# A change to a kernel

A Trainium2 kernel in raw Bass. Each change is traced through the code before it is run; then its result is given, and at the end why.

## The inputs

From the reference program:

~~~python
kernel_name = 'mk_adaln_d1_jaxref_r4_999bcd'
_drawn_inputs = setup_inputs
def setup_inputs(seed: int=0):
    np.random.seed(seed)
    _w = jnp.asarray
    def _L0_attn_setup():
        import jax, jax.numpy as jnp
        import numpy as np
        E = 256
        H = 16
        D = E // H
        WIN = 64
        STRIDE = 128
        G = 1
        B = 2
        L = 4097
        key = jax.random.key(seed)
        ks = jax.random.split(key, 9)
        s = 0.02
        return {'hidden_states': jax.random.normal(ks[0], (B, L, E), jnp.float32), 'Wq': jax.random.normal(ks[1], (E, E), jnp.float32) * s, 'bq': jnp.zeros((E,), jnp.float32), 'Wk': jax.random.normal(ks[2], (E, E), jnp.float32) * s, 'bk': jnp.zeros((E,), jnp.float32), 'Wv': jax.random.normal(ks[3], (E, E), jnp.float32) * s, 'bv': jnp.zeros((E,), jnp.float32), 'Wo': jax.random.normal(ks[4], (E, E), jnp.float32) * s, 'bo': jnp.zeros((E,), jnp.float32)}
    _L0_attn_in = _L0_attn_setup()
    def _L0_ffn_setup():
        import jax, jax.numpy as jnp
        import numpy as np
        def _binarize(w):
            alpha = jax.lax.stop_gradient(jnp.mean(jnp.abs(w), axis=1, keepdims=True))
            bw = alpha * jnp.sign(w)
            return w + jax.lax.stop_gradient(bw - w)
        key = jax.random.key(seed)
        k1, k2, k3, k4, k5 = jax.random.split(key, 5)
        D, H = (256, 1024)
        x = jax.random.normal(k1, (64, 196, D), dtype=jnp.float32)
        w1 = jax.random.normal(k2, (H, D), dtype=jnp.float32) * 0.02
        b1 = jax.random.normal(k3, (H,), dtype=jnp.float32) * 0.02
        w2 = jax.random.normal(k4, (D, H), dtype=jnp.float32) * 0.02
        b2 = jax.random.normal(k5, (D,), dtype=jnp.float32) * 0.02
        return {'x': x, 'w1': w1, 'b1': b1, 'w2': w2, 'b2': b2}
    _L0_ffn_in = _L0_ffn_setup()
    _L0_c = _w((lambda *s: np.random.randn(*s).astype(np.float32) * 0.05)(8, 256))
    _L0_wmod = _w((lambda *s: np.random.randn(*s).astype(np.float32) * 0.05)(256, 6 * 256) * 256 ** (-0.5))
    _d = {'L0_attn_hidden_states': _L0_attn_in['hidden_states'], 'L0_attn_Wq': _L0_attn_in['Wq'], 'L0_attn_bq': _L0_attn_in['bq'], 'L0_attn_Wk': _L0_attn_in['Wk'], 'L0_attn_bk': _L0_attn_in['bk'], 'L0_attn_Wv': _L0_attn_in['Wv'], 'L0_attn_bv': _L0_attn_in['bv'], 'L0_attn_Wo': _L0_attn_in['Wo'], 'L0_attn_bo': _L0_attn_in['bo'], 'L0_ffn_w1': _L0_ffn_in['w1'], 'L0_ffn_b1': _L0_ffn_in['b1'], 'L0_ffn_w2': _L0_ffn_in['w2'], 'L0_ffn_b2': _L0_ffn_in['b2'], 'L0_c': _L0_c, 'L0_wmod': _L0_wmod}
    _x0 = _d['L0_attn_hidden_states']
    _d['L0_attn_hidden_states'] = jax.random.normal(jax.random.fold_in(jax.random.key(seed), 1), (8, 1024, 256), dtype=_x0.dtype)
    del _x0
    return _d
def setup_inputs(seed=0):
    import zlib
    import numpy as np
    out = dict(_drawn_inputs(seed))
    spreads = {'L0_attn_bq': (0.0, 0.8),
     'L0_attn_bk': (0.0, 0.8),
     'L0_attn_bv': (0.0, 0.8),
     'L0_attn_bo': (0.0, 0.331)}
    factors = {'L0_attn_Wq': 8.0,
     'L0_attn_Wk': 8.0,
     'L0_attn_Wv': 8.0,
     'L0_attn_Wo': 8.0,
     'L0_ffn_w1': 3.301,
     'L0_ffn_b1': 8.0,
     'L0_ffn_w2': 3.201,
     'L0_ffn_b2': 8.0}
    for name, (base, spread) in spreads.items():
        noise = np.random.default_rng([zlib.crc32(name.encode()), seed]).standard_normal(out[name].shape)
        drawn = base * np.exp(spread * noise) if base else spread * noise
        out[name] = jnp.asarray(drawn.astype(out[name].dtype))
    for name, factor in factors.items():
        out[name] = (out[name] * factor).astype(out[name].dtype)
    return out
~~~

## The kernel

This version passes the check below. Parts that the changes do not touch are left out, as marked.

~~~python
from contextlib import ExitStack
import concourse.bass as bass
from concourse import mybir
ALU = mybir.AluOpType
ACT = mybir.ActivationFunctionType
AX = mybir.AxisListType.X
F32 = mybir.dt.float32
F32R = mybir.dt.float32r
P = 128
NB = 8
L = 1024
E = 256
EC = E // P
H = 16
D = E // H
WIN = 64
QUARTERS = 4
PAD = P // QUARTERS
HALF = L // 2
F = 1024
FC = F // P
SLOTS = 4
SCALE = float(D) ** -0.5
EPS = 1e-5
DVE_BEFORE, DVE_FIRST, DVE_STEPS = 19, 12, 12
F_BEFORE, F_STEPS = 2, 6
SA, CA, SB, CB = range(4)
TOK = 512
# ... lines 29 to 35 stand in the diff
    return not isinstance(value, int) or value > 0
def known_below(value, limit):
    return not isinstance(value, int) or value < limit
def known_from(value, limit):
    return not isinstance(value, int) or value >= limit
def batches(engine, iteration):
# ... lines 42 to 47 left out
def ring_uses(it):
    if it < 0:
        return list(RING_FIRST)
    uses = [n for n in RING if 0 <= it + RING_LAG.get(n, 1) < NB]
    return uses + ["A2"] if it == NB - 1 else uses
def ring_use(name, b):
    it = b if name == "A2" else b - RING_LAG.get(name, 1)
    if isinstance(it, int):
        n = sum(len(ring_uses(k)) for k in range(-1, it)) + ring_uses(it).index(name)
        return n + 1, n % 2, n // 2 + 1
    n = RING.index(name)
    return (RING_BEFORE + len(RING) * (it - 1) + n + 1, n % 2,
            RING_BEFORE // 2 + len(RING) // 2 * (it - 1) + n // 2 + 1)
def adaln_block(nc, x, wq, bq, wk, bk, wv, bv, wo, bo, w1, w1t, b1, w2t, b2, ct, wmod, wkt, ident_in, hmask_in, out):
    x1 = nc.dram_tensor("x1_between", (NB, L, E), F32).ap()
    gates = nc.dram_tensor("gates_between", (NB, 2 * E), F32).ap()
    with ExitStack() as ctx:
        def sb(name, shape, dt=F32, stack=ctx):
            return stack.enter_context(nc.sbuf_tensor(name, shape, dt))
        def sem(name, stack=ctx):
            return stack.enter_context(nc.semaphore(name))
        ident = sb("ident", [P, P])
        modt = sb("modt", [P, 4, EC, NB])
        neg_half = sb("neg_half", [P, 4])
        x_pair = sb("x_pair", [P, 8, E])
        h_full = sb("h_full", [P, EC, L])
# ... lines 74 to 99 left out
def ffn_units(dram):
    return dram.rearrange("b (u t p) e -> (b u) p t e", p=P, t=TT)
def phase_a(nc, psum, ident, modt, neg_half, x_pair, h_full, first, ffn, x1_stored, x_in_loaded,
            x, wq, bq, wk, bk, wv, bv, wo, bo, w1, w1t, b1, w2t, b2, ct, wmod, wkt, ident_in, hmask_in, gates, x1):
    with ExitStack() as ctx:
        def sb(name, shape, dt=F32):
# ... lines 106 to 112 stand in the diff
        w_o = sb("w_o", [P, EC, E])
        w_hi = sb("w_hi", [P, 3, EC, E], F32R)
        w_lo = sb("w_lo", [P, 3, EC, E], F32R)
        bias_q = sb("bias_q", [P, EC])
        bias_k = sb("bias_k", [P, EC])
        bias_v = sb("bias_v", [P, EC])
        bias_o = sb("bias_o", [P, E])
        bias_w = sb("bias_w", [P, E])
        hmask = sb("hmask", [P, EC, H])
        head_half = sb("head_half", [P, 2])
        bias_kh = sb("bias_kh", [P, EC, 2])
        ones = sb("ones", [P, P])
        stacked = sb("stacked", [P, H])
# ... lines 126 to 137 left out
        h_hi = sb("h_hi", [P, EC, HALF], F32R)
        h_lo = sb("h_lo", [P, EC, HALF], F32R)
        q_full = sb("q_full", [P, EC, HALF])
        k_split = sb("k_split", [P, EC, 2, HALF])
        v_diag = sb("v_diag", [P, 2, 8, H // 2, 2 * D])
# ... lines 143 to 181 left out
        g_inv = sb("g_inv", [P, NB * H])
        g_prob_t = sb("g_prob_t", [P, 2, P])
        g_rows = sb("g_rows", [P, E])
        g_mix = sb("g_mix", [P, EC, NB, H])
        g_mod = sb("g_mod", [P, EC, NB * H])
        g_all = sb("g_all", [P, EC, NB * H])
        g_ctx = sb("g_ctx", [P, EC, NB])
        w_k = prob[:, 0, 0:EC * E].rearrange("p (c n) -> p c n", c=EC)
# ... lines 190 to 194 left out
        x_n_first = h_full[:, 0, :].rearrange("p (t e) -> p t e", e=E)
# ... lines 196 to 198 left out
        mixed = psum[6]
        small = psum[7]
        x_ln_loaded = [sem(f"x_ln_loaded{i}") for i in range(2)]
        x_win_loaded = [sem(f"x_win_loaded{i}") for i in range(2)]
        x_rest_loaded = sem("x_rest_loaded")
        gate_loaded = [sem(f"gate_loaded{i}") for i in range(2)]
# ... lines 205 to 211 stand in the diff
        g_again_loaded = sem("g_again_loaded")
        w_loaded = sem("w_loaded")
        signs_ready = sem("signs_ready")
        abs_ready = sem("abs_ready")
        gates_stored = sem("gates_stored")
        gates_ready = sem("gates_ready")
# ... lines 218 to 220 left out
        mod_rest_full = sem("mod_rest_full")
        gates_full = sem("gates_full")
        bias_full = sem("bias_full")
        weights_rounded = sem("weights_rounded")
        weights_ready = sem("weights_ready")
        masks_ready = sem("masks_ready")
        v_zeroed = sem("v_zeroed")
        constants_ready = sem("constants_ready")
        dve_step = sem("dve_step")
# ... lines 230 to 235 left out
        stage_free = [sem(f"stage_free{i}") for i in range(2)]
        h_lo_ready = sem("h_lo_ready")
# ... lines 238 to 282 left out
        def _(sp):
            def load_x_ln(b, half):
                for dram, tile in transfers(x[b], x_ln[:, 4 * half:4 * half + 4, :], half):
                    sp.dma_start(tile, dram).then_inc(x_ln_loaded[half], 16)
# ... lines 287 to 291 left out
            def load_gate(b, par):
                row = gates[b:b + 1, 0:E] if isinstance(b, int) else gates[bass.ds(b, 1), 0:E]
                sp.dma_start(gate_now[:, par, :], row.broadcast_to([P, E])).then_inc(gate_loaded[par], 16)
# ... lines 295 to 302 left out
            def load_ffn_weights():
# ... lines 304 to 310 left out
                ):
                    sp.dma_start(dst, src).then_inc(w_loaded, 16)
# ... lines 313 to 315 left out
            sp.dma_start(ident[:], ident_in).then_inc(ident_loaded, 16)
            load_x_ln(0, 1)
            sp.dma_start(g_x[:], x[:, 0, :]).then_inc(g_x_loaded, 16)
            sp.dma_start(wmod_sb[:, :, 2 * E:6 * E], wmod_cols[:, :, 2 * E:6 * E]).then_inc(mod_rest_loaded, 16)
            for half in range(2):
                sp.wait_ge(xn_ready[half], 1)
# ... lines 322 to 353 left out
            for half in range(2):
                sp.wait_ge(xn_ready[half], NB)
# ... lines 356 to 358 left out
        def _(pe):
# ... lines 360 to 367 left out
            def ring_bank(name, b):
                n, bank, nth = ring_use(name, b)
                if positive(nth - 1):
                    pe.wait_ge(stage_free[bank], nth - 1)
                return stage[bank]
            def taken(name, b):
                n, bank, nth = ring_use(name, b)
                pe.wait_ge(stage_free[bank], nth)
            def turn_x(b, par, half, c):
                bank = ring_bank(f"X{half}{c}", b)
                if c == 0:
                    pe.wait_ge(xn_ready[half], b + 1)
# ... lines 380 to 383 left out
            def project(b, name, which, c):
                bank = ring_bank(name, b)
                pe.wait_ge(h_lo_ready, 2 * b + 2)
                cols = slice(c * P, (c + 1) * P)
                exact(bank[:], [(w_hi[:, which, e, cols], w_lo[:, which, e, cols]) for e in range(EC)],
                      [(h_hi[:, e, :], h_lo[:, e, :]) for e in range(EC)]).then_inc(stage_full, 1)
# ... lines 390 to 397 left out
            def scores(b, m):
                n, c = pair(b, m), m // 2
                if m % 2 == 0:
                    if isinstance(b, int) and b == 0:
                        taken(f"K{c}", b)
                    taken(f"Q{c}", b)
                if positive(n):
                    pe.wait_ge(shifted, n)
                for p in range(4):
                    for j2 in range(2):
                        rows = slice(32 * (2 * (m % 2) + j2), 32 * (2 * (m % 2) + j2) + 32)
                        for par in range(2):
                            tok = slice(p * P + par * WIN, p * P + (par + 1) * WIN)
                            done = nc.tensor.matmul(score[j2][64 * par:64 * par + 64, p * P:(p + 1) * P],
                                                    q_full[rows, c, tok], k_split[rows, c, :, tok],
                                                    start=True, stop=True)
                done.then_inc(score_full, 1)
# ... lines 415 to 463 left out
            def global_hop(b):
# ... lines 465 to 467 left out
                nc.tensor.matmul(small[0:1, 0:P], g_max[:], ident[:], start=True, stop=True).then_inc(small_full, 1)
            def global_hop_back(b):
                pe.wait_ge(small_free, small_use(b, HOP))
                nc.tensor.matmul(small[:, P:P + 1], g_top[:], ones[0:1, 0:1], start=True, stop=True).then_inc(small_full, 1)
# ... lines 472 to 492 left out
            def modulations(blocks, loaded, full):
                pe.wait_ge(loaded, 16)
                for j, blk in blocks:
                    for c in range(EC):
                        col = (j * EC + c) * NB
                        for e in range(EC):
                            done = nc.tensor.matmul(turned[0][:, col:col + NB],
                                                    wmod_sb[:, e, blk * E + c * P:blk * E + (c + 1) * P],
                                                    c_s[:, e, :], start=e == 0, stop=e == EC - 1)
                done.then_inc(full, 1)
            def gate_products():
                for j, blk in enumerate((2, 5)):
                    for e in range(EC):
                        done = nc.tensor.matmul(turned[1][0:NB, j * E:(j + 1) * E], c_s[:, e, :],
                                                wmod_sb[:, e, blk * E:(blk + 1) * E], start=e == 0, stop=e == EC - 1)
                done.then_inc(gates_full, 1)
# ... lines 509 to 559 left out
            def iteration(b, par):
                cur, prev, nxt = known_below(b, NB), known_from(b, 1), known_below(b, NB - 1)
# ... lines 562 to 598 left out
                if cur:
                    global_flip(b)
                    mix(b, 0, par)
                if cur:
# ... lines 603 to 605 left out
                if nxt:
                    project(b + 1, "K1", WK, 1)
                    scores(b + 1, 0)
# ... lines 609 to 611 left out
                if nxt:
                    project(b + 1, "Q1", WQ, 1)
                    global_hop_back(b + 1)
                if last:
                    mean_w2()
                if last:
                    global_values()
            pe.wait_ge(silu_ready, 1)
            modulations(((SA, 0), (CA, 1)), mod_loaded, mod_full)
# ... lines 621 to 642 stand in the diff
            batches(pe, iteration)
        @block.scalar
        def _(act):
            def filled(name, b):
                n, bank, nth = ring_use(name, b)
                act.wait_ge(stage_full, n)
                return stage[bank], stage_free[bank]
            def modulate(b, par, half, c):
                bank, free = filled(f"X{half}{c}", b)
                act.wait_ge(mod_now_ready, b + 1)
                if half == 0 and positive(2 * b + c - 1):
                    act.wait_ge(h_lo_ready, 2 * b + c - 1)
                cols = slice(half * HALF, (half + 1) * HALF)
                shift, scale = mod_now[:, par, 0, c:c + 1], mod_now[:, par, 1, c:c + 1]
                if half == 0:
                    nc.scalar.activation(h_hi[:, c, :], bank[:], ACT.Identity, scale=scale, bias=shift)
                nc.scalar.activation(h_full[:, c, cols], bank[:], ACT.Identity, scale=scale,
                                     bias=shift).then_inc(free, 1)
            def take_keys(b, c):
                bank, free = filled(f"K{c}", b)
                for h2 in range(2):
                    done = nc.scalar.activation(k_split[:, c, h2, :], bank[:], ACT.Identity,
                                                scale=head_half[:, h2:h2 + 1], bias=bias_kh[:, c, h2:h2 + 1])
                done.then_inc(free, 1)
            def take_queries(b, c):
                bank, free = filled(f"Q{c}", b)
                nc.scalar.activation(q_full[:, c, :], bank[:], ACT.Identity, bias=bias_q[:, c:c + 1]).then_inc(free, 1)
            def take_values(b, par_b, two):
                bank, free = filled(f"V{two}", b)
                if isinstance(b, int) and b == 0:
                    act.wait_ge(v_zeroed, 1)
                for par in range(2):
                    src = bank[64 * par:64 * par + 64, :].rearrange("k (p j h d) -> k p j h d", p=2, j=H // 2, h=2)
                    for h2 in range(2):
                        dst = v_diag[64 * h2:64 * h2 + 64, par_b, 4 * two + par:4 * two + par + 3:2, :,
# ... lines 678 to 680 left out
            def take_inverse(b, c):
# ... lines 682 to 684 left out
                nc.scalar.copy(inv_t[:], bank[:]).then_inc(free, 1)
# ... lines 686 to 712 left out
            def iteration(b, par):
                cur, prev, nxt = known_below(b, NB), known_from(b, 1), known_below(b, NB - 1)
# ... lines 715 to 734 left out
                if nxt:
                    modulate(b + 1, 1 - par, 1, 0)
                    modulate(b + 1, 1 - par, 1, 1)
                if cur:
# ... lines 739 to 741 left out
                if cur:
# ... lines 743 to 749 left out
                if cur:
                    copy_turned(b, 2)
                if nxt:
                    take_keys(b + 1, 1)
                if cur:
                    exponentials(b, 3)
                if known_below(b, NB - 2):
# ... lines 757 to 789 stand in the diff
        @block.vector
        def _(dve):
            steps = {"at": 0}
            def step():
                steps["at"] = steps["at"] + 1
                return steps["at"]
            def filled(name, b):
                n, bank, nth = ring_use(name, b)
                dve.wait_ge(stage_full, n)
                return stage[bank], stage_free[bank]
            def shift_scores(b, m):
                n = pair(b, m)
                dve.wait_ge(score_full, n + 1)
                rows = [score[j2][:].rearrange("q (s k) -> q s k", k=WIN) for j2 in range(2)]
                for j2 in range(2):
                    done = nc.vector.reduce_max(row_max[:, j2, :], rows[j2], AX)
                done.then_inc(dve_step, 1)
                dve.wait_ge(dve_step, step())
                if positive(2 * n - 2):
                    dve.wait_ge(turned_full, 2 * n - 2)
                for j2 in range(2):
                    done = nc.vector.tensor_tensor(
                        prob[:, m % 2, j2 * 512:(j2 + 1) * 512].rearrange("q (s k) -> q s k", k=WIN), rows[j2],
                        row_max[:, j2, :].unsqueeze(2).broadcast_to([P, 8, WIN]), ALU.subtract)
                done.then_inc(shifted, 1)
            def invert_sums(b, m):
                c = m // 2
                dve.wait_ge(exp_done, pair(b, m) + 1)
                nc.vector.reduce_sum(row_sum[:, c, m % 2, :], prob[:, m % 2, :].rearrange("q (s k) -> q s k", k=WIN),
                                     AX).then_inc(dve_step, 1)
                dve.wait_ge(dve_step, step())
# ... lines 821 to 825 left out
            def statistics(b, half):
                tiles = 2 if half == 0 else 4
                dve.wait_ge(x_ln_loaded[half], 16 * tiles * (b + 1))
                if positive(b):
                    dve.wait_ge(xn_ready[half], b)
                for t in range(4 * half, 4 * half + 4):
                    done = nc.vector.bn_stats(stats[:, t, :], x_ln[:, t, :])
                done.then_inc(dve_step, 1)
                dve.wait_ge(dve_step, step())
                nc.vector.memset(var_eps[:, 4 * half:4 * half + 4], EPS)
                for t in range(4 * half, 4 * half + 4):
                    done = nc.vector.bn_aggr(mean_var[:, t, :], stats[:, t, :])
                done.then_inc(dve_step, 1)
                dve.wait_ge(dve_step, step())
                if half == 0:
                    nc.vector.tensor_scalar_mul(neg_mean[:], mean_var[:, 0:4, 0], -1.0)
                part = var_eps[:, 4 * half:4 * half + 4]
                nc.vector.tensor_tensor(part, part, mean_var[:, 4 * half:4 * half + 4, 1],
                                        ALU.add).then_inc(stats_ready, 1)
            def normalise(b, par, half):
                dve.wait_ge(rstd_ready, 2 * b + half + 1)
                if known_from(b, 2):
                    dve.wait_ge(small_full, small_use(b - 2, MIX))
                for t in range(4 * half, 4 * half + 4):
                    done = nc.vector.tensor_scalar(x_n[:, par, t, :], x_ln[:, t, :], mean_var[:, t, 0:1],
                                                   rstd[:, t:t + 1], ALU.subtract, ALU.mult)
                done.then_inc(xn_ready[half], 1)
            def pick_modulation(b, par):
                src = modt[:, SA:CA + 1, :, b:b + 1] if isinstance(b, int) else modt[:, SA:CA + 1, :, bass.ds(b, 1)]
                nc.vector.tensor_copy(mod_now[:, par, :, :],
                                      src.rearrange("p j c b -> p j (c b)")).then_inc(mod_now_ready, 1)
# ... lines 857 to 861 left out
            def take_context(b, par, c):
                n, bank, nth = ring_use(f"I{c}", b)
                dve.wait_ge(stage_free[bank], nth)
                dve.wait_ge(mix_done, 2 * b + c + 1)
                nc.vector.tensor_tensor(ctx_full[:, par, c, :], mixed[:], inv_t[:], ALU.mult).then_inc(ctx_done, 1)
            def gate_out(b, par, two):
# ... lines 868 to 870 left out
                nc.vector.tensor_tensor(attn_tmp[:, two, :].rearrange("p (t e) -> p t e", e=E),
                                        bank[:].rearrange("p (t e) -> p t e", e=E),
                                        gate_now[:, par, :].unsqueeze(1).broadcast_to([P, 2, E]), ALU.mult).then_inc(free, 1)
            def global_max(b):
                n, bank, nth = ring_use("G", b)
                dve.wait_ge(stage_free[bank], nth)
                nc.vector.reduce_max(g_max[:], g_score[:], AX).then_inc(g_max_ready, 1)
            def global_top(b):
                dve.wait_ge(small_full, small_use(b, HOP))
                by_head = small[0:1, 0:P].rearrange("a (t h) -> a h t", h=PAD)
                nc.vector.reduce_max(g_top[:].rearrange("a (r h) -> a r h", h=PAD),
                                     by_head.unsqueeze(1).broadcast_to([1, QUARTERS, PAD, QUARTERS]),
                                     AX).then_inc(small_free, 1)
# ... lines 884 to 894 left out
            def take_flip(b):
                bank, free = filled("F", b)
                at = slice(b, b + 1) if isinstance(b, int) else bass.ds(b, 1)
                nc.vector.tensor_copy(g_mix[:, :, at, :].rearrange("p c b h -> p c (b h)"),
                                      bank[:, 0:EC * H].rearrange("p (c h) -> p c h", c=EC)).then_inc(free, 1)
            def global_statistics():
                dve.wait_ge(g_x_loaded, 16)
                nc.vector.bn_stats(g_stats[:], g_x[:]).then_inc(dve_step, 1)
                dve.wait_ge(dve_step, step())
                nc.vector.bn_aggr(g_mean_var[:], g_stats[:]).then_inc(dve_step, 1)
                dve.wait_ge(dve_step, step())
                nc.vector.tensor_scalar_add(g_var_eps[:], g_mean_var[:, 1:2], EPS).then_inc(g_var_ready, 1)
            def normalise_tokens():
                dve.wait_ge(g_rstd_ready, 1)
                nc.vector.tensor_scalar(g_x_n[:], g_x[:], g_mean_var[:, 0:1], g_rstd[:], ALU.subtract,
                                        ALU.mult).then_inc(g_taken, 1)
            def modulate_tokens():
                dve.wait_ge(g_product, G_TURNED)
                turned_x = small[:, 0:EC * NB].rearrange("p (c b) -> p c b", c=EC)
                nc.vector.tensor_tensor(h_tok[:], turned_x, modt[:, CA, :, :], ALU.mult).then_inc(dve_step, 1)
                dve.wait_ge(dve_step, step())
                nc.vector.tensor_tensor(h_tok[:], h_tok[:], modt[:, SA, :, :], ALU.add).then_inc(g_taken, 1)
            def take_token_queries():
# ... lines 918 to 921 left out
                dve.wait_ge(dve_step, step())
# ... lines 923 to 927 left out
            def take_directions():
# ... lines 929 to 937 left out
                dve.wait_ge(dve_step, step())
            def spread_sums():
                dve.wait_ge(small_free, small_use(NB - 1, TURN))
                nc.vector.tensor_tensor(g_spread[:], g_sums[:].unsqueeze(2).broadcast_to([P, NB, H]),
                                        stacked[:].unsqueeze(1).broadcast_to([P, NB, H]), ALU.mult).then_inc(g_taken, 1)
            def modulate_mix():
                n, bank, nth = ring_use("F", NB - 1)
                mod = g_mod[:].rearrange("p c (b h) -> p c b h", h=H)
                dve.wait_ge(g_product, G_SUMMED)
                nc.vector.reciprocal(g_inv[:], small[:, 0:NB * H]).then_inc(dve_step, 1)
                dve.wait_ge(dve_step, step())
                dve.wait_ge(stage_free[bank], nth)
                nc.vector.tensor_tensor(g_mod[:], g_mix[:].rearrange("p c b h -> p c (b h)"),
                                        g_inv[:].unsqueeze(1).broadcast_to([P, EC, NB * H]),
                                        ALU.mult).then_inc(dve_step, 1)
                dve.wait_ge(dve_step, step())
# ... lines 954 to 957 left out
                dve.wait_ge(dve_step, step())
# ... lines 959 to 962 left out
            def take_global_values():
# ... lines 964 to 969 left out
                dve.wait_ge(dve_step, step())
                nc.vector.reduce_sum(g_ctx[:], g_all[:].rearrange("p c (b h) -> p c b h", h=H),
                                     AX).then_inc(dve_step, 1)
                dve.wait_ge(dve_step, step())
                nc.vector.tensor_tensor(g_ctx[:], g_ctx[:], bias_v[:].unsqueeze(2).broadcast_to([P, EC, NB]),
                                        ALU.add).then_inc(g_taken, 1)
            def finish_tokens():
# ... lines 977 to 979 left out
                dve.wait_ge(dve_step, step())
                nc.vector.tensor_tensor(g_add[:], g_add[:], g_gate[:], ALU.mult).then_inc(dve_step, 1)
                dve.wait_ge(dve_step, step())
                nc.vector.tensor_tensor(g_x_again[:], g_x_again[:], g_add[:], ALU.add).then_inc(g_taken, 1)
            def mean_w1():
                dve.wait_ge(w_loaded, 16 * 5)
                nc.vector.reduce_sum(w1_sum[:], w1_raw, AX, apply_absolute_value=True).then_inc(dve_step, 1)
                dve.wait_ge(dve_step, step())
                nc.vector.tensor_scalar_mul(ffn.alpha1, w1_sum[:], 1.0 / E)
            def magnitudes_w2():
                dve.wait_ge(signs_ready, 1)
                nc.vector.scalar_tensor_tensor(w2t_raw, w2t_raw, -1.0, w2t_raw, ALU.mult, ALU.max).then_inc(abs_ready, 1)
# ... lines 992 to 994 left out
            def first_unit_statistics():
# ... lines 996 to 999 left out
                dve.wait_ge(dve_step, step())
# ... lines 1001 to 1003 left out
                dve.wait_ge(dve_step, step())
                nc.vector.tensor_scalar_add(first.var_eps, first.mean_var[:, :, 1], EPS).then_inc(first.stats_ready, 1)
            def normalise_first_unit():
                dve.wait_ge(first.rstd_ready, 1)
                for t in range(TT):
                    done = nc.vector.tensor_scalar(x_n_first[:, t, :], x_pair[:, t, :], first.mean_var[:, t, 0:1],
                                                   first.rstd[:, t:t + 1], ALU.subtract, ALU.mult)
                done.then_inc(first.xn_ready, 1)
            def iteration(b, par):
                cur, prev, nxt = known_below(b, NB), known_from(b, 1), known_below(b, NB - 1)
                after = known_below(b, NB - 2)
                last = isinstance(b, int) and b == NB - 1
                if not isinstance(b, int) or 1 <= b < NB - 1:
# ... lines 1017 to 1022 stand in the diff
                    pick_modulation(b + 1, 1 - par)
                    pick_keys(b + 1, 1 - par)
                if cur:
                    invert_sums(b, 0)
                if cur:
                    shift_scores(b, 1)
                if prev:
                    take_context(b - 1, 1 - par, 1)
                if cur:
# ... lines 1032 to 1037 left out
                if after:
                    statistics(b + 2, 0)
                if last:
                    mean_w1()
                if cur:
                    invert_sums(b, 1)
                if prev and cur:
                    gate_out(b - 1, 1 - par, 0)
                if cur:
                    shift_scores(b, 2)
# ... lines 1048 to 1051 left out
                if cur:
                    invert_sums(b, 2)
                if cur:
                    shift_scores(b, 3)
# ... lines 1056 to 1058 left out
                if cur:
                    take_flip(b)
                if last:
                    modulate_mix()
                if after:
                    statistics(b + 2, 1)
                if nxt:
                    global_top(b + 1)
                if cur:
# ... lines 1068 to 1088 stand in the diff
            nc.vector.tensor_copy(flat[:, SA, :], mods[:, SA, :])
# ... lines 1090 to 1118 stand in the diff
            nc.vector.tensor_scalar(gate_sign[:], rows, 0.0, 2.0, ALU.is_ge, ALU.mult)
            nc.vector.tensor_scalar_mul(gate_rows[:], rows, -1.0).then_inc(dve_step, 1)
            dve.wait_ge(dve_step, step())
            nc.vector.scalar_tensor_tensor(gate_rows[:], gate_rows[:], 0.25, rows, ALU.max, ALU.max).then_inc(dve_step, 1)
# ... lines 1123 to 1131 stand in the diff
            assert steps["at"] == DVE_BEFORE, steps
            batches(dve, iteration)
            first_unit_statistics()
            normalise_first_unit()
        @block.gpsimd
        def _(pool):
            def power(b, half):
                pool.wait_ge(stats_ready, 2 * b + half + 1)
                cols = slice(4 * half, 4 * half + 4)
                nc.gpsimd.tensor_tensor(rstd[:, cols], var_eps[:, cols], neg_half[:],
                                        ALU.pow).then_inc(rstd_ready, 1)
                if half == 0 and known_from(b, 1):
                    pool.wait_ge(rstd_ready, 2 * b + 1)
                    nc.gpsimd.tensor_tensor(offset[:], neg_mean[:], rstd[:, cols], ALU.mult).then_inc(offset_ready, 1)
            def spread_inverse(b, c):
                pool.wait_ge(inv_ready, 2 * b + c + 1)
                nc.gpsimd.tensor_tensor(inv_wide[:, c, :].rearrange("q (n d) -> q n d", d=D),
                                        row_inv[:, c, :].unsqueeze(2).broadcast_to([P, 32, D]),
                                        ones[:, 0:D].unsqueeze(1).broadcast_to([P, 32, D]),
                                        ALU.mult).then_inc(inv_spread, 1)
            def low_h(b, c):
                n, bank, nth = ring_use(f"X0{c}", b)
                pool.wait_ge(stage_free[bank], nth)
                nc.gpsimd.tensor_tensor(h_lo[:, c, :], h_full[:, c, 0:HALF], h_hi[:, c, :].bitcast(F32),
                                        ALU.subtract).then_inc(h_lo_ready, 1)
            def gate_biases(b, par):
                pool.wait_ge(gate_loaded[par], moved_before(b, par) + 16)
                nc.gpsimd.tensor_tensor(gated_bias[:, 0, :], bias_w[:], gate_now[:, par, :], ALU.mult)
                nc.gpsimd.tensor_tensor(gated_bias[:, 1, :], bias_o[:], gate_now[:, par, :],
                                        ALU.mult).then_inc(bias_gated, 1)
# ... lines 1162 to 1172 left out
            def add_out(b, par, two):
                n, bank, nth = ring_use(f"W{two}", b)
                pool.wait_ge(stage_free[bank], nth)
# ... lines 1176 to 1178 left out
            def iteration(b, par):
                cur, prev, nxt = known_below(b, NB), known_from(b, 1), known_below(b, NB - 1)
                if prev:
                    add_win_bias(b - 1, 1 - par)
                if nxt:
                    low_h(b + 1, 0)
                    low_h(b + 1, 1)
                if known_below(b, NB - 2):
                    power(b + 2, 0)
                if cur:
# ... lines 1189 to 1191 left out
                if cur:
                    gate_biases(b, par)
                    add_rest(b)
                if known_below(b, NB - 2):
                    power(b + 2, 1)
                if cur:
# ... lines 1198 to 1211 stand in the diff
            pool.wait_ge(first.stats_ready, 1)
            nc.gpsimd.tensor_tensor(first.rstd, first.var_eps, neg_half[:], ALU.pow).then_inc(first.rstd_ready, 1)
def phase_b(nc, psum, ident, modt, neg_half, x_pair, h_full, first, ffn, x1_stored, x_in_loaded, gates, x1, out):
    units = NB * L // TOK
    DOWN_AT = (2, 4, 6, 7)
    x1_units, out_units = ffn_units(x1), ffn_units(out)
    with ExitStack() as ctx:
        def sb(name, shape, dt=F32):
            return ctx.enter_context(nc.sbuf_tensor(name, shape, dt))
        def sem(name):
            return ctx.enter_context(nc.semaphore(name))
# ... lines 1223 to 1227 left out
        x_n = h_full[:, 0, :].rearrange("p (t e) -> p t e", e=E)
# ... lines 1229 to 1233 left out
        h_hi = sb("f_h_hi", [P, 2, EC, TOK], F32R)
        h_lo = sb("f_h_lo", [P, 2, EC, TOK], F32R)
# ... lines 1236 to 1270 left out
        def _(sp):
            def load(v, par, batch):
                src = x1_units[v] if isinstance(v, int) else x1_units[bass.ds(v, 1)].rearrange(
                    "u p t e -> (u p) t e")
                sp.dma_start(x_in[:, par, :, :], src).then_inc(x_in_loaded[par], 16)
                load_gate(par, batch)
            def load_gate(par, batch):
                row = gates[batch:batch + 1, E:2 * E] if isinstance(batch, int) else gates[bass.ds(batch, 1), E:2 * E]
                sp.dma_start(gate_now[:, par, :], row.broadcast_to([P, E])).then_inc(f_gate_loaded[par], 16)
# ... lines 1280 to 1282 left out
            def iteration(v, par, batch):
# ... lines 1284 to 1291 left out
                elif known_from(v, 1):
                    sp.wait_ge(y_ready, TT * v)
                    dst = out_units[v - 1] if isinstance(v, int) else out_units[bass.ds(v - 1, 1)].rearrange(
                        "u p t e -> (u p) t e")
                    sp.dma_start(dst, y[:, 1 - par, :, :]).then_inc(y_stored[1 - par], 16)
# ... lines 1297 to 1300 left out
        def _(pe):
# ... lines 1302 to 1331 left out
            def iteration(v, par, batch):
                cur, prev = known_below(v, units), known_from(v, 1)
# ... lines 1334 to 1344 left out
        def _(act):
            def modulate(v, par, c):
                act.wait_ge(f_turned_full, 2 * v + c + 1)
                act.wait_ge(f_mod_ready, v + 1)
                if positive(2 * v + c - 1):
                    act.wait_ge(f_h_lo_ready, 2 * v + c - 1)
                shift, scale = mod_now[:, par, 0, c:c + 1], mod_now[:, par, 1, c:c + 1]
                nc.scalar.activation(h_new[:, c, :], turned[c][:], ACT.Identity, scale=scale, bias=shift)
                nc.scalar.activation(h_hi[:, par, c, :], turned[c][:], ACT.Identity, scale=scale,
                                     bias=shift).then_inc(f_h_hi_ready, 1)
# ... lines 1355 to 1375 left out
        def _(dve):
            steps = {"at": 0}
            def step():
                steps["at"] = steps["at"] + 1
                return steps["at"]
            def statistics(v, par):
                dve.wait_ge(x_in_loaded[par], moved_before(v, par) + 16)
                for t in range(TT):
                    done = nc.vector.bn_stats(stats[:, t, :], x_in[:, par, t, :])
                done.then_inc(f_step, 1)
                dve.wait_ge(f_step, step())
                nc.vector.memset(var_eps, EPS)
                for t in range(TT):
                    done = nc.vector.bn_aggr(mean_var[:, t, :], stats[:, t, :])
                done.then_inc(f_step, 1)
                dve.wait_ge(f_step, step())
                nc.vector.tensor_tensor(var_eps, var_eps, mean_var[:, :, 1], ALU.add).then_inc(f_stats_ready, 1)
            def normalise(v, par):
                dve.wait_ge(f_rstd_ready, v + 1)
                if positive(2 * v):
                    dve.wait_ge(f_turned_full, 2 * v)
                for t in range(TT):
                    done = nc.vector.tensor_scalar(x_n[:, t, :], x_in[:, par, t, :], mean_var[:, t, 0:1],
                                                   rstd[:, t:t + 1], ALU.subtract, ALU.mult)
                done.then_inc(f_xn_ready, 1)
            def pick_modulation(v, par, batch):
                src = modt[:, SB:CB + 1, :, batch:batch + 1] if isinstance(batch, int) else modt[
                    :, SB:CB + 1, :, bass.ds(batch, 1)]
                nc.vector.tensor_copy(mod_now[:, par, :, :],
                                      src.rearrange("p j c b -> p j (c b)")).then_inc(f_mod_ready, 1)
            def low_activation(v, par, f):
                bank = hidden[f % 4][:]
                dve.wait_ge(gelu_done, FC * v + f + 1)
                if f % 2 == 1:
                    nc.vector.tensor_copy(act_hi[:, par, f, :], bank).then_inc(f_step, 1)
                    dve.wait_ge(f_step, step())
                nc.vector.tensor_tensor(act_lo[:, par, f, :], bank, act_hi[:, par, f, :].bitcast(F32),
                                        ALU.subtract).then_inc(act_lo_ready, 1)
# ... lines 1414 to 1421 left out
            def iteration(v, par, batch):
                if not isinstance(v, int) or 1 <= v < units - 1:
                    steps["at"] = F_BEFORE + F_STEPS * v
                cur, prev, nxt = known_below(v, units), known_from(v, 1), known_below(v, units - 1)
# ... lines 1426 to 1441 left out
        def _(pool):
            def power(v):
                pool.wait_ge(f_stats_ready, v + 1)
                if positive(v):
                    pool.wait_ge(f_xn_ready, v)
                nc.gpsimd.tensor_tensor(rstd, var_eps, neg_half[:], ALU.pow).then_inc(f_rstd_ready, 1)
            def low_h(v, par, c):
                pool.wait_ge(f_h_hi_ready, 2 * v + c + 1)
                nc.gpsimd.tensor_tensor(h_lo[:, par, c, :], h_new[:, c, :], h_hi[:, par, c, :].bitcast(F32),
                                        ALU.subtract).then_inc(f_h_lo_ready, 1)
# ... lines 1452 to 1471 left out
            def iteration(v, par, batch):
                cur, prev, nxt = known_below(v, units), known_from(v, 1), known_below(v, units - 1)
# ... lines 1474 to 1514 left out
~~~

## The check

Each version is built for the chip and then run in the instruction-level simulator with its race detector on. The run must end, and the outputs must be finite and agree with the reference within bounds. A version can fail by a data race, a semaphore race, a deadlock, NaN or inf, wrong values, a read of memory that it has not written, or a refusal by the build. The simulator fills memory that was never written with NaN and refuses most reads of bytes that still belong to an earlier tile.

## Change 1, to the kernel above

~~~diff
--- before.py
+++ after.py
@@ -29,7 +29,7 @@
 TT = TOK // P
 X1_STORES = 5
 RING = ("V0", "V1", "I1", "X00", "X01", "X10", "X11", "W0", "K0", "I0", "Q0", "G", "F", "K1", "W1", "Q1")
-RING_FIRST = ("X00", "X01", "X10", "X11", "K0", "Q0", "K1", "Q1", "G")
+RING_FIRST = ("X00", "X01", "K0", "Q0", "K1", "Q1", "X10", "X11", "G")
 RING_LAG = {"V0": 0, "V1": 0, "I0": 0, "F": 0, "I1": -1, "W0": -1, "W1": -1}
 RING_BEFORE = 22
 def positive(value):
@@ -106,7 +106,7 @@
             return ctx.enter_context(nc.sbuf_tensor(name, shape, dt))
         def sem(name):
             return ctx.enter_context(nc.semaphore(name))
-        WQ, WK, WV = range(3)
+        WK, WQ, WV = range(3)
         w_q = sb("w_q", [P, EC, E])
         w_v = sb("w_v", [P, EC, E])
         w_kt = sb("w_kt", [P, EC, E])
@@ -205,7 +205,8 @@
         c_loaded = sem("c_loaded")
         mod_loaded = sem("mod_loaded")
         mod_rest_loaded = sem("mod_rest_loaded")
-        qkv_loaded = sem("qkv_loaded")
+        qk_loaded = sem("qk_loaded")
+        small_loaded = sem("small_loaded")
         ident_loaded = sem("ident_loaded")
         setup_loaded = sem("setup_loaded")
         g_x_loaded = sem("g_x_loaded")
@@ -621,22 +622,22 @@
             pe.wait_ge(ident_loaded, 16)
             turn_x(0, 0, 0, 0)
             turn_x(0, 0, 0, 1)
+            pe.wait_ge(weights_ready, 1)
+            project(0, "K0", WK, 0)
+            project(0, "Q0", WQ, 0)
+            project(0, "K1", WK, 1)
+            scores(0, 0)
+            project(0, "Q1", WQ, 1)
             turn_x(0, 0, 1, 0)
             turn_x(0, 0, 1, 1)
             global_tokens()
-            pe.wait_ge(weights_ready, 1)
-            project(0, "K0", WK, 0)
-            project(0, "Q0", WQ, 0)
+            modulations(((SB, 3), (CB, 4)), mod_rest_loaded, mod_rest_full)
             global_queries()
-            pe.wait_ge(setup_loaded, 16 * 7)
-            pe.wait_ge(masks_ready, 1)
+            gate_products()
+            pe.wait_ge(masks_ready, 2)
             global_directions()
             value_bias_out()
-            scores(0, 0)
-            project(0, "K1", WK, 1)
-            project(0, "Q1", WQ, 1)
-            modulations(((SB, 3), (CB, 4)), mod_rest_loaded, mod_rest_full)
-            gate_products()
+            pe.wait_ge(weights_ready, 2)
             global_scores(0, 0)
             global_hop(0)
             global_hop_back(0)
@@ -757,33 +758,38 @@
                     normalise_first_half(b + 2, par)
                 if nxt:
                     take_queries(b + 1, 1)
+            def round_weights(which, src):
+                nc.scalar.copy(w_hi[:, which, :, :], src).then_inc(weights_rounded, 1)
             act.dma_start(c_t[:], ct.rearrange("(c p) b -> p c b", p=P)).then_inc(c_loaded, 16)
-            for dst, src in ((w_k, wk), (w_q[:], wq), (w_v[:], wv)):
-                act.dma_start(dst, src.rearrange("(c p) n -> p c n", p=P)).then_inc(qkv_loaded, 16)
+            for dst, src in ((w_k, wk), (w_q[:], wq)):
+                act.dma_start(dst, src.rearrange("(c p) n -> p c n", p=P)).then_inc(qk_loaded, 16)
             act.wait_ge(c_loaded, 16)
             nc.scalar.activation(c_e[:], c_t[:], ACT.Exp, scale=-1.0).then_inc(silu_exp, 1)
+            for dst, src in ((hmask[:], hmask_in), (bias_q[:], bq), (bias_k[:], bk)):
+                act.dma_start(dst, src).then_inc(small_loaded, 16)
             for dst, src in (
+                (w_v[:], wv.rearrange("(c p) n -> p c n", p=P)),
                 (w_kt[:], wkt.rearrange("(c p) n -> p c n", p=P)),
                 (w_o[:], wo.rearrange("(c p) n -> p c n", p=P)),
-                (hmask[:], hmask_in),
-                (bias_q[:], bq),
-                (bias_k[:], bk),
                 (bias_v[:], bv),
                 (bias_o[:], bo.rearrange("(a n) -> a n", a=1).broadcast_to([P, E])),
             ):
                 act.dma_start(dst, src).then_inc(setup_loaded, 16)
-            act.wait_ge(qkv_loaded, 16 * 3)
-            for which, src in ((WK, w_k), (WQ, w_q[:]), (WV, w_v[:])):
-                nc.scalar.copy(w_hi[:, which, :, :], src).then_inc(weights_rounded, 1)
-            for half in range(2):
-                for c in range(EC):
-                    modulate(0, 0, half, c)
+            act.wait_ge(qk_loaded, 16 * 2)
+            round_weights(WK, w_k)
+            round_weights(WQ, w_q[:])
+            modulate(0, 0, 0, 0)
+            modulate(0, 0, 0, 1)
             act.wait_ge(masks_ready, 1)
-            act.wait_ge(setup_loaded, 16 * 7)
+            act.wait_ge(small_loaded, 16 * 3)
             take_keys(0, 0)
             take_queries(0, 0)
             take_keys(0, 1)
+            act.wait_ge(setup_loaded, 16 * 5)
+            round_weights(WV, w_v[:])
             take_queries(0, 1)
+            modulate(0, 0, 1, 0)
+            modulate(0, 0, 1, 1)
             take_global_scores(0, 0)
             normalise_first_half(1, 1)
             batches(act, iteration)
@@ -1017,6 +1023,7 @@
                     steps["at"] = DVE_BEFORE + DVE_FIRST + DVE_STEPS * (b - 1)
                 if cur:
                     global_shift(b)
+                if cur and known_from(b, 1):
                     shift_scores(b, 0)
                 if nxt:
                     normalise(b + 1, 1 - par, 1)
@@ -1068,21 +1075,37 @@
                     invert_sums(b, 3)
                 if prev:
                     gate_out(b - 1, 1 - par, 1)
+            def low_parts(which, src):
+                dve.wait_ge(weights_rounded, which + 1)
+                return nc.vector.tensor_tensor(w_lo[:, which, :, :], src, w_hi[:, which, :, :].bitcast(F32),
+                                               ALU.subtract)
+            def low_first_h(c):
+                n, bank, nth = ring_use(f"X0{c}", 0)
+                dve.wait_ge(stage_free[bank], nth)
+                nc.vector.tensor_tensor(h_lo[:, c, :], h_full[:, c, 0:HALF], h_hi[:, c, :].bitcast(F32),
+                                        ALU.subtract).then_inc(h_lo_ready, 1)
+            nc.vector.memset(neg_half[:], -0.5).then_inc(constants_ready, 1)
+            nc.vector.memset(ones[:], 1.0)
             nc.vector.memset(bias_heads[:], 0.0)
             nc.vector.memset(keys[:], 0.0)
-            nc.vector.memset(ones[:], 1.0)
-            nc.vector.memset(neg_half[:], -0.5).then_inc(constants_ready, 1)
-            statistics(0, 0)
             dve.wait_ge(silu_exp, 1)
             nc.vector.tensor_scalar_add(c_e[:], c_e[:], 1.0).then_inc(dve_step, 1)
             dve.wait_ge(dve_step, step())
             nc.vector.reciprocal(c_e[:], c_e[:]).then_inc(dve_step, 1)
             dve.wait_ge(dve_step, step())
             nc.vector.tensor_tensor(c_s[:], c_e[:], c_t[:], ALU.mult).then_inc(silu_ready, 1)
-            statistics(0, 1)
+            statistics(0, 0)
+            low_parts(WK, w_k)
             normalise(0, 0, 0)
-            global_statistics()
-            normalise(0, 0, 1)
+            low_parts(WQ, w_q[:]).then_inc(weights_ready, 1)
+            dve.wait_ge(small_loaded, 16 * 3)
+            dve.wait_ge(ident_loaded, 16)
+            nc.vector.reduce_sum(stacked[:], ident[:].rearrange("p (t h) -> p h t", h=PAD)[:, 0:H, :], AX)
+            nc.vector.reduce_sum(head_half[:], hmask[:, 0, 0:H // 2].rearrange("p (g h) -> p h g", h=2),
+                                 AX).then_inc(dve_step, 1)
+            dve.wait_ge(dve_step, step())
+            nc.vector.tensor_tensor(bias_kh[:], bias_k[:].unsqueeze(2).broadcast_to([P, EC, 2]),
+                                    head_half[:].unsqueeze(1).broadcast_to([P, EC, 2]), ALU.mult).then_inc(masks_ready, 1)
             dve.wait_ge(mod_full, 1)
             flat = modt[:].rearrange("p j c b -> p j (c b)")
             mods = turned[0][:, 0:4 * EC * NB].rearrange("p (j n) -> p j n", j=4)
@@ -1090,29 +1113,27 @@
             nc.vector.tensor_scalar_add(flat[:, CA, :], mods[:, CA, :], 1.0).then_inc(dve_step, 1)
             dve.wait_ge(dve_step, step())
             pick_modulation(0, 0)
+            low_first_h(0)
+            low_first_h(1)
+            global_statistics()
+            statistics(0, 1)
             normalise_tokens()
-            for n, (which, src) in enumerate(((WK, w_k), (WQ, w_q[:]), (WV, w_v[:]))):
-                dve.wait_ge(weights_rounded, n + 1)
-                done = nc.vector.tensor_tensor(w_lo[:, which, :, :], src, w_hi[:, which, :, :].bitcast(F32),
-                                               ALU.subtract)
-            done.then_inc(weights_ready, 1)
-            modulate_tokens()
-            dve.wait_ge(setup_loaded, 16 * 7)
-            dve.wait_ge(ident_loaded, 16)
-            nc.vector.reduce_sum(stacked[:], ident[:].rearrange("p (t h) -> p h t", h=PAD)[:, 0:H, :], AX)
-            nc.vector.reduce_sum(head_half[:], hmask[:, 0, 0:H // 2].rearrange("p (g h) -> p h g", h=2),
-                                 AX).then_inc(dve_step, 1)
-            dve.wait_ge(dve_step, step())
-            nc.vector.tensor_tensor(bias_kh[:], bias_k[:].unsqueeze(2).broadcast_to([P, EC, 2]),
-                                    head_half[:].unsqueeze(1).broadcast_to([P, EC, 2]), ALU.mult)
+            normalise(0, 0, 1)
             for c in range(EC):
                 done = nc.vector.tensor_scalar_mul(bias_heads[:, c, :, 0:H],
                                                    hmask[:, c, :].unsqueeze(1).broadcast_to([P, QUARTERS, H]),
                                                    bias_k[:, c:c + 1])
             done.then_inc(masks_ready, 1)
+            low_parts(WV, w_v[:]).then_inc(weights_ready, 1)
+            shift_scores(0, 0)
+            modulate_tokens()
             take_token_queries()
+            dve.wait_ge(setup_loaded, 16 * 5)
             take_directions()
             pick_keys(0, 0)
+            dve.wait_ge(mod_rest_full, 1)
+            nc.vector.tensor_copy(flat[:, SB, :], mods[:, SB, :])
+            nc.vector.tensor_scalar_add(flat[:, CB, :], mods[:, CB, :], 1.0)
             statistics(1, 0)
             dve.wait_ge(gates_full, 1)
             rows = turned[1][0:NB, :]
@@ -1123,9 +1144,6 @@
             dve.wait_ge(dve_step, step())
             nc.vector.scalar_tensor_tensor(gate_rows[:], gate_sign[:], 1.0, gate_rows[:], ALU.subtract,
                                            ALU.mult).then_inc(gates_ready, 1)
-            dve.wait_ge(mod_rest_full, 1)
-            nc.vector.tensor_copy(flat[:, SB, :], mods[:, SB, :])
-            nc.vector.tensor_scalar_add(flat[:, CB, :], mods[:, CB, :], 1.0)
             global_max(0)
             global_top(0)
             statistics(1, 1)
@@ -1198,14 +1216,12 @@
                     spread_inverse(b, 1)
                 if prev:
                     add_out(b - 1, 1 - par, 1)
+            nc.gpsimd.memset(v_diag[:], 0.0).then_inc(v_zeroed, 1)
             pool.wait_ge(constants_ready, 1)
             power(0, 0)
-            power(0, 1)
             pool.wait_ge(g_var_ready, 1)
             nc.gpsimd.tensor_tensor(g_rstd[:], g_var_eps[:], neg_half[0:NB, 0:1], ALU.pow).then_inc(g_rstd_ready, 1)
-            low_h(0, 0)
-            low_h(0, 1)
-            nc.gpsimd.memset(v_diag[:], 0.0).then_inc(v_zeroed, 1)
+            power(0, 1)
             power(1, 0)
             power(1, 1)
             batches(pool, iteration)
~~~

### Trace

1. Hunks in order.
 - `RING_FIRST`: X10 and X11 move behind Q1 (banks `stage[0/1]`, `stage_full`, `stage_free`).
 - `WK, WQ, WV = range(3)`: index order in `w_hi`, `w_lo`.
 - Semaphores: `qkv_loaded` goes; `qk_loaded` and `small_loaded` come.
 - PE prologue: projections and `scores(0, 0)` move ahead of the X1 turns; `weights_ready` waits at 1 and 2, `masks_ready` at 2; rest modulations and gate products move up.
 - ACT prologue: loads split over three semaphores; rounding split; `modulate` of half 1 moves to the end.
 - DVE `iteration`: `shift_scores(b, 0)` only for b >= 1.
 - DVE prologue: new `low_parts` and `low_first_h`; reordering; `shift_scores(0, 0)` added; two `masks_ready` and two `weights_ready` increments.
 - DVE: the SB/CB copies leave their old place after the gate rows.
 - Pool prologue: `low_h(0, c)` removed; `v_diag` memset first; `power(0, 1)` later.

2. Ring. With b = 0, `it` is -1 for X, K, Q and G, and `ring_use` gives (n+1, bank, nth): X00 (1,0,1), X01 (2,1,1), K0 (3,0,2), Q0 (4,1,2), K1 (5,0,3), Q1 (6,1,3), X10 (7,0,4), X11 (8,1,4), G (9,0,5). PE issues X00, X01, K0, Q0, K1, Q1, X10, X11, then G in `global_scores(0, 0)`. ACT drains in the same order: two `modulate`, `take_keys(0, 0)`, `take_queries(0, 0)`, `take_keys(0, 1)`, `take_queries(0, 1)`, two `modulate`, `take_global_scores`. The list still has nine names, so later numbering through the sums in `ring_use` is unchanged. The ring agrees with both engines.

3. Can PE deadlock around `scores(0, 0)`? K1 needs `stage_free[0]` >= 2, given by `take_keys(0, 0)`. `scores(0, 0)` needs `stage_free[0]` >= 2 and `stage_free[1]` >= 2, given by `take_queries(0, 0)`. ACT reaches both after `masks_ready` 1 and `small_loaded` 48; neither needs a later PE instruction. `take_keys(0, 1)` needs `stage_full` 5, issued before the scores. No cycle.

4. Weights. ACT increments `weights_rounded` in the order WK, WQ, WV, and `low_parts` waits `which + 1`: 1, 2, 3 with the new indices. `weights_ready` 1 is put on the WQ subtraction, which follows WK on DVE's strict FIFO. PE waits 1 before K/Q and 2 before `global_scores`, ahead of the batches that project V. `w_v` is one of the five `setup_loaded` transfers; ACT waits 16 * 5 before rounding it, and DVE reaches it through `weights_rounded` 3. Every read has its load.

5. Small inputs. `hmask`, `bias_q` and `bias_k` are the three `small_loaded` transfers, waited at 48 by DVE before the masks and by ACT before the keys. `stacked` needs `ident`, covered by `ident_loaded` 16. `bias_kh` carries the first `masks_ready` increment and `bias_heads` the second; PE waits 2 for `global_directions`. PE no longer waits on `setup_loaded` before `global_directions` and `value_bias_out`, which may read `w_kt`, `w_o` and `bias_v`. Is that closed? PE then waits `masks_ready` 2, which DVE gives before `low_parts(WV)`, the printed wait that implies `setup_loaded`. The bodies of the two PE functions are left out (lines 509 to 559), including any wait on a DVE hand-over, so this stays open.

6. Low part of h. `low_first_h(c)` waits `stage_free[c]` >= 1, given by the second activation of `modulate(0, 0, 0, c)`; the `h_hi` activation precedes it on ACT's strict FIFO. Two SBUF operands to SBUF is legal on DVE. It increments `h_lo_ready` to 2, and `project` of block 0 waits 2. Pool's later increments from `low_h(1, c)` sit behind X0c of block 1, which PE turns only after having passed that wait, so DVE's two always come first. Closed.

7. Overlay. `w_k` is `prob[:, 0, 0:512]`, and `shift_scores(0, 0)` writes all of `prob[:, 0, :]`. DVE's own read in `low_parts(WK)` is covered by DVE's later `dve_step` waits, and ACT's rounding read is covered by `weights_rounded` 1. Views on lines 190 to 194 are left out and cannot be checked. `v_diag` is zeroed earlier; its consumer still waits `v_zeroed`.

8. Pool and DVE. `neg_half` carries `constants_ready` before `power(0, 0)`. `power(0, 1)` needs `stats_ready` 2 from `statistics(0, 1)`, and Pool first waits `g_var_ready`, which DVE gives just before in `global_statistics()`. `normalise_tokens()` waits `g_rstd_ready`, which Pool gives before `power(0, 1)`. No cycle.

9. DVE step numbers. `step()` raises a Python counter each time code is emitted, and the prologue ends with `assert steps["at"] == DVE_BEFORE, steps`, with `DVE_BEFORE` 19. The old prologue, counted in its order: `statistics(0, 0)` 2; silu 4; `statistics(0, 1)` 6; `global_statistics` 8; modulation 9; `modulate_tokens` 10; `head_half` 11; `take_token_queries` 12; `take_directions` 13; `statistics(1, 0)` 15; gate rows 17; `statistics(1, 1)` 19. That counts the one printed `step()` line in each of the two partly hidden functions and matches the constant exactly.

10. Does the new prologue give 19 as well? Silu 2; `statistics(0, 0)` 4; `head_half` 5; modulation 6; `global_statistics` 8; `statistics(0, 1)` 10; `shift_scores(0, 0)` 11, through its printed `dve.wait_ge(dve_step, step())` after the `reduce_max`; `modulate_tokens` 12; `take_token_queries` 13; `take_directions` 14; `statistics(1, 0)` 16; gate rows 18; `statistics(1, 1)` 20.

11. Could something removed offset the extra one? `low_parts`, `low_first_h` and the moved SB/CB copies call no `step()`, and the removed lines contain only `step()` calls that reappear among the added ones. Hidden function bodies are the same in both versions, so the difference is +1 whatever they hold. The constant line `DVE_BEFORE, DVE_FIRST, DVE_STEPS = 19, 12, 12` lies outside every hunk, as does the assert. So 20 == 19 is false and an AssertionError is raised while the DVE block is emitted.

12. Does the move at least keep the later numbers? Block 0 drops one step, 12 to 11, and 20 + 11 = 31 equals `DVE_BEFORE + DVE_FIRST` at b = 1. The numbering from the second trip on would therefore still agree, but the assert stands before `batches(dve, iteration)` and does not depend on that sum.

13. Weighing. The ring, the split load semaphores, the new low-part work and the `prob` overlay all close on printed lines; the hidden PE readers in step 5 are only possible faults. The assert is certain, independent of any schedule, and is met before anything is simulated. The forecast is that the build stops on the DVE step-count assertion, with 20 against 19.

Verdict before the run: the build refuses it (chance of passing: 3 in 100).

### Result

The version was refused by the build.

~~~text
AssertionError: {'at': 20}
  line 1528, in kernel: adaln_block(nc, *args, out)
  line 80, in adaln_block: phase_a(nc, psum, ident, modt, neg_half, x_pair, h_full, first, ffn, x1_stored, x_in_loaded,
  line 796, in phase_a: @block.vector
  line 1150, in _: assert steps["at"] == DVE_BEFORE, steps
~~~

## Trying a fix

Steps 9 to 12 of the trace found this fault. The message's `{'at': 20}` is the prologue total with `shift_scores(0, 0)` included, and `DVE_BEFORE` is still 19. Both constants must follow the moved step: 20 before the blocks and 11 in block 0.

~~~diff
--- before.py
+++ after.py
@@ -23,5 +23,5 @@
 SCALE = float(D) ** -0.5
 EPS = 1e-5
-DVE_BEFORE, DVE_FIRST, DVE_STEPS = 19, 12, 12
+DVE_BEFORE, DVE_FIRST, DVE_STEPS = 20, 11, 12
 F_BEFORE, F_STEPS = 2, 6
 SA, CA, SB, CB = range(4)
~~~

The assert compares 20 with 20, and block 1 still starts at 20 + 11 = 31, the count that block 0 now leaves, so every wait in `batches` matches its increments. The risk is a second fault hidden by the build stop: an overlay view on lines 190 to 194, or a left-out PE body that relied on the removed `setup_loaded` wait. The printed hand-overs close, so a pass is likely. Chance of passing: 81 in 100.

The patched version failed with a data race.

~~~text
RaceCondition: Single-core race (core 0)
READ(h_full) without proper synchronization with prior op WRITE(h_full) which is Activation instruction #27, but this READ is only synchronized with Activation instructions through #26.
Prior Instruction I-2493 : ACT Activation wait:S[mod_now_ready]>=1 out=[dt.float32@h_full_set+1536:[[2048, 128], [1, 512]]] in=[dt.float32@bank1_set:[[512, 128], [1, 512]], dt.float32@mod_now_set+1:[[8, 128], [1, 1]], dt.float32@mod_now_set+3:[[8, 128], [1, 1]], 0] func=ActivationFunctionType.Identity  update:S[stage_free1]++1
Current Instruction I-501 :  PE Matmult out=[dt.float32@bank0_set+32768:[[512, 32], [1, 256]]] in=[dt.float32@h_full_set+1536:[[2048, 128], [1, 256]], dt.float32@key_now_set+32:[[128, 128], [1, 32]]] start_tensor_calc=False stop_tensor_calc=True tile_size=(128, 32) tile_position=(0, 64) 
~~~

### A second try, on top of the first

The first fault is gone: the assert passed, and a race that it hid now shows. In the message, I-501 is the PE matmul of `global_scores(0, 0)`; it reads `h_full` at +1536, chunk 1 of the second half, which I-2493, `modulate(0, 0, 1, 1)`, writes before its `stage_free1` increment. PE is ordered only through Activation #26, not #27. In the new `RING_FIRST`, X11 is use 8, bank 1, number 4, and G is use 9, bank 0, so G's `ring_bank` waits only for `stage_free[0]` at 4, which covers X10. Formerly Q1's wait for `stage_free[1]` at 3 covered X11, then number 2. Moving X11 behind Q1 removed that cover. A wait for X11's own release supplies it. Later blocks keep ring uses between X11 and G.

~~~diff
--- before.py
+++ after.py
@@ -639,4 +639,5 @@
             value_bias_out()
             pe.wait_ge(weights_ready, 2)
+            taken("X11", 0)
             global_scores(0, 0)
             global_hop(0)
~~~

`taken("X11", 0)` waits for `stage_free[1]` at 4, which the second-half `modulate` on chunk 1 gives, so all of `h_full` is written before G reads it. ACT reaches that increment without any later PE work, and the next bank 1 increment follows this wait, so neither deadlock nor semaphore race appears. A further race hidden in left-out lines remains possible, since the simulator stopped at the first one. Chance of passing: 80 in 100.

The patched version passed the check.

The run confirms the race is gone and that waits and increments balance from `20, 11, 12`; it was not run on a chip. The patch cures both faults. It holds PE before `global_scores(0, 0)` until the last X1 turn is taken and gives up no part of the change. The first forecast's "The printed hand-overs close" is false: X11's to PE was open. The body of `global_scores`, with its turn on the ring and its reads of `h_full`, is left out; that its turn is covered only through X10 is read from the ring numbers and from the message, and the passing patch bears it out. No other printed place needs the same mend.

## Why change 1 failed

Two faults stood here. The first is in the count: each `step()` call raises a Python counter while the vector block is emitted, so a call moved into the prologue must move in the constants too. Before the change, prologue and `DVE_BEFORE` agreed. The rule comes from the code.

The second is on the ring. Waiting for a use's turn on a bank shows that the earlier uses of that bank were released, and with them what the releasing engine did before; it shows nothing of a later release of the other bank. A matmul that reads what ACT wrote from the other bank needs some wait that is met only after that write, such as one on that bank's `stage_free`. In the passing kernel K0, Q0, K1 and Q1 lay between the X turns and G, and their own waits on both banks covered the four `h_full` writes. The change put X10 and X11 directly before G, so X10 stayed covered, by the shared bank, and X11 did not. This rule comes from `ring_bank` and was borne out by the race.

On a chip. The build refuses this version, so no program exists and nothing reaches a chip.

The trace in hindsight. Steps 9 to 11 decided the first result, and step 12's sum of 31 is borne out by the patched version. Step 2 gave the uses of X11 and G rightly but checked only ring order, not whether PE had waited for X11's release before `global_scores(0, 0)` read `h_full`. Step 13 therefore goes too far in saying that the ring closes and that only the hidden readers of step 5 are possible faults. It also goes too far on the `prob` overlay, since step 7 left the views on lines 190 to 194 unchecked. Step 5 left the `setup_loaded` reads open; the patched version passes without a new wait there, so the check found no fault in them.

To carry over. When a change moves a call that emits a counted wait from a loop body into the prologue, recount the emitted steps on both sides against the constants that the code asserts. When it reorders uses of a two-bank ring, ask for each reader which wait now covers the write from the other bank.
